# A change to a kernel

A Trainium2 kernel in raw Bass. Each change is traced through the code before it is run; then its result is given, and at the end why.

## The kernel

This version passes the check below. Parts that the changes do not touch are left out, as marked.

~~~python
from contextlib import ExitStack
import concourse.bass as bass
from concourse import mybir
ALU = mybir.AluOpType
ACT = mybir.ActivationFunctionType
F32 = mybir.dt.float32
BF16 = mybir.dt.bfloat16
I32 = mybir.dt.int32
AX = mybir.AxisListType.X
DVE = (mybir.EngineType.DVE,)
PE = (mybir.EngineType.PE,)
SP = (mybir.EngineType.SP,)
P = 128
U = 5
# ... lines 15 to 17 left out
def gps_layer(nc, x, src, dst, edge_weight, gnn_W, gnn_b, Wq, Wk, Wv, Wm, W1, W2, g1, b1, g2, b2,
              gate_w, gate_b, ew1, ew2, ew3, out):
    N, C = x.shape
    KC = C // P
    NT = -(-N // P)
    LAST = N - (NT - 1) * P
    TURNS = NT // U
    E = src.shape[0]
    GE = 25
    EP = N // GE
    NG = E // (EP * GE)
# ... lines 29 to 37 left out
    NE = gate_w.shape[1]
    EH = ew1.shape[2]
    EHC = EH // P
    ETILES = (2 * N + NE * (P - 1)) // P
# ... lines 42 to 53 stand in the diff
        def sem(name):
            return ctx.enter_context(nc.semaphore(name))
        xn = sb("xn", [P, NT, C])
        xnT = sb("xnT", [P, KC, NT * P])
# ... lines 58 to 61 left out
        iota = sb("iota", [P, P])
        iota1 = sb("iota1", [P, P])
        before = sb("before", [P, P])
        after = sb("after", [P, P])
# ... lines 66 to 80 left out
        values = sb("values", [P, U, KC, P + 1])
        KV = sb("KV", [P, KC, P + 1])
        KVd = sb("KVd", [P, KC, P + HPC])
        logits = sb("logits", [P, NT, NE])
        slots = sb("slots", [P, 2, NT], I32)
        slot_parts = sb("slot_parts", [P, 2, 2, NT], I32)
        token = sb("token", [P, NT, 2])
# ... lines 88 to 93 stand in the diff
        epsc = sb("epsc", [P, 1])
# ... lines 95 to 101 stand in the diff
        bin_f = sb("bin_f", [EP, NG * GE])
        piece = sb("piece", [EP, PIECES, NG * GE], BF16)
        in_bin = sb("in_bin", [EP, BINS, GE])
        count = sb("count", [EP, 1 + BINS * GE])
# ... lines 106 to 110 left out
        place_i = sb("place_i", [EP, 3, GE], I32)
# ... lines 112 to 116 left out
        pairs = [sb(f"pairs{h}", [1, 2, STEPS], I32) for h in range(2)]
        gather_i = [sb(f"gather_i{h}", [P, GT], I32) for h in range(2)]
# ... lines 119 to 121 left out
        hot = xn[:, :, :].rearrange("p t c -> p (t c)")[:, 0:STEPS * P].rearrange("p (k c) -> p k c", c=P)
        at = [NT * C]
        def ring(width, slots_=U, start=None):
            if start is not None:
                at[0] = start
            a = arena[:, at[0]:at[0] + slots_ * width].rearrange("p (s c) -> p s c", c=width)
            at[0] += slots_ * width
            return a
        tok = ring(C)
        feat = ring(C)
        neg = ring(C)
        wide = ring(2 * C)
        assert at[0] <= 2 * NT * C
        e_xT = ring(C, 2, 0)
        e_act = ring(EH, 2)
        e_hid = ring(EH, 2)
        e_y = ring(C, 2)
        e_space = xnT[:, :, :].rearrange("p k n -> p (k n)")
        slot_size = 2 * KC * EH + EHC * C
        e_slots = [arena[:, at[0] + s * slot_size:at[0] + (s + 1) * slot_size] for s in range(WS - 1)] + [e_space[:, 0:slot_size]]
        e_w1, e_w2, e_w3 = ([a[:, b:b + n] for a in e_slots]
                            for b, n in ((0, KC * EH), (KC * EH, KC * EH), (2 * KC * EH, EHC * C)))
        assert at[0] + (WS - 1) * slot_size <= 2 * NT * C
        e_x = e_space[:, slot_size:slot_size + WS * C].rearrange("p (s c) -> p s c", c=C)
# ... lines 146 to 151 stand in the diff
        n3 = ring(C)
# ... lines 153 to 161 stand in the diff
            for s in shape:
                n *= s
            a = arena[:, r_at[0]:r_at[0] + n]
            r_at[0] += n
# ... lines 166 to 169 left out
        bank = [psum[:, i * 512:(i + 1) * 512] for i in range(8)]
# ... lines 171 to 176 left out
        edges_loaded, weights_loaded, first_weights, zero_pad = sem("edges_loaded"), sem("weights_loaded"), sem("first_weights"), sem("zero_pad")
        consts_ready, var_ready, std_ready, xn_ready, xn_stored = sem("consts_ready"), sem("var_ready"), sem("std_ready"), sem("xn_ready"), sem("xn_stored")
        x_loaded = [sem(f"x_loaded{i}") for i in range(TURNS)]
        gnn_turned, gnnT_ready = sem("gnn_turned"), sem("gnnT_ready")
        ring_tok, ring_turned, ring_feat, ring_kept = sem("ring_tok"), sem("ring_turned"), sem("ring_feat"), sem("ring_kept")
        ring_kv, ring_v, ring_kexp, ring_k = sem("ring_kv"), sem("ring_v"), sem("ring_kexp"), sem("ring_k")
        kv_summed, kvd_ready = sem("kv_summed"), sem("kvd_ready")
        counts_ready, prefix_ready, record_ready, ordered_ready, list_ready = sem("counts_ready"), sem("prefix_ready"), sem("record_ready"), sem("ordered_ready"), sem("list_ready")
        hot_ready, met, flushed, group_added = sem("hot_ready"), sem("met"), sem("flushed"), sem("group_added")
        gathered = [[sem(f"gathered{h}_{q}") for q in range(GT // GC)] for h in range(2)]
        scaled, places_ready, slot_hot_ready = sem("scaled"), sem("places_ready"), sem("slot_hot_ready")
        x_back, x_base = sem("x_back"), sem("x_base")
        ring_q, ring_qneg, ring_qexp, ring_qelu = sem("ring_q"), sem("ring_qneg"), sem("ring_qexp"), sem("ring_qelu")
        ring_att, ring_msg, ring_msgT, ring_msgT_sb = sem("ring_att"), sem("ring_msg"), sem("ring_msgT"), sem("ring_msgT_sb")
        ring_mm, ring_n1, ring_n1T, ring_n1T_sb = sem("ring_mm"), sem("ring_n1"), sem("ring_n1T"), sem("ring_n1T_sb")
        ring_h, ring_h_sb, ring_h2, ring_h2_read = sem("ring_h"), sem("ring_h_sb"), sem("ring_h2"), sem("ring_h2_read")
        ring_nbr, ring_nbrT, ring_nbrT_sb, ring_gnn, ring_gnn_sb, ring_x1 = sem("ring_nbr"), sem("ring_nbrT"), sem("ring_nbrT_sb"), sem("ring_gnn"), sem("ring_gnn_sb"), sem("ring_x1")
        ring_n3, n3_stored, ring_n3T, ring_n3T_sb, ring_gate, logits_made = sem("ring_n3"), sem("n3_stored"), sem("ring_n3T"), sem("ring_n3T_sb"), sem("ring_gate"), sem("logits_made")
        ring_var = [sem(f"ring_var{n}") for n in range(3)]
        ring_std = [sem(f"ring_std{n}") for n in range(3)]
# ... lines 197 to 209 stand in the diff
            return t + 1
        def tile_of(a, i, j):
            return a[:].rearrange("p (a b) c -> p a b c", b=U)[:, bass.ds(i, 1), j, :].rearrange("p a c -> p (a c)")
        def xnT_of(k, i, j):
            return xnT[:, k, :].rearrange("p (a b c) -> p a b c", b=U, c=P)[:, bass.ds(i, 1), j, :].rearrange("p a c -> p (a c)")
        def edges_of(a, g):
            return a.rearrange("p (g c) -> p g c", c=GE)[:, bass.ds(g, 1), :].rearrange("p g c -> p (g c)")
# ... lines 217 to 221 left out
        def _(sp):
            sp.sem_inc(n3_stored, 16)
            for i in range(TURNS - 1):
                sp.dma_start(xn[:, i * U:(i + 1) * U, :], x_tiles[:, i * U:(i + 1) * U, :]).then_inc(x_loaded[i], 16)
            sp.dma_start(xn[:, NT - U:NT - 1, :], x_tiles[:, NT - U:NT - 1, :]).then_inc(x_loaded[TURNS - 1], 16)
            sp.wait_ge(zero_pad, 1)
            sp.dma_start(xn[0:LAST, NT - 1, :], x[(NT - 1) * P:N, :]).then_inc(x_loaded[TURNS - 1], 16)
            chunks = "(k p) n -> p k n"
            for a, b in ((gnn_raw[:, :, :], gnn_W), (wkv[:, :, 0:C], Wk), (wkv[:, :, C:2 * C], Wv)):
                sp.dma_start(a, b.rearrange(chunks, p=P)).then_inc(first_weights, 16)
            for a, b in ((src_i, src), (dst_i, dst), (wgt[:, :], edge_weight)):
                sp.dma_start(a, b.rearrange("(p c) -> p c", p=EP)).then_inc(edges_loaded, 16)
            loads = [(wq[:, :, :], Wq.rearrange(chunks, p=P)), (wm[:, :, :], Wm.rearrange(chunks, p=P)),
                     (w1[:, :, :], W1.rearrange(chunks, p=P)),
                     (w2[:, :, :], W2.rearrange(chunks, p=P)), (gw[:, :, :], gate_w.rearrange(chunks, p=P)),
                     (g2r[:, :], g2.rearrange("(a c) -> a c", a=1).to_broadcast([P, C])),
                     (bias_row[:, 0, :], b2.rearrange("(a c) -> a c", a=1).to_broadcast([P, C])),
                     (bias_row[:, 1, :], gnn_b.rearrange("(a c) -> a c", a=1).to_broadcast([P, C])),
                     (gate_row[:, :], gate_b.rearrange("(a c) -> a c", a=1).to_broadcast([P, NE]))]
            for a, b in loads:
                sp.dma_start(a, b).then_inc(weights_loaded, 16)
            with nc.allow_non_contiguous_dma(reason="two short columns"):
                for k in range(KC):
                    sp.dma_start(g1c[:, k:k + 1], g1[k * P:(k + 1) * P].rearrange("(p a) -> p a", a=1)).then_inc(weights_loaded, 16)
                    sp.dma_start(b1c[:, k:k + 1], b1[k * P:(k + 1) * P].rearrange("(p a) -> p a", a=1)).then_inc(weights_loaded, 16)
            sp.wait_ge(xn_ready, TURNS)
# ... lines 248 to 253 stand in the diff
                else:
# ... lines 255 to 261 stand in the diff
                for a, tiles, rest in ((x_again, x_tiles, x), (xn_again, xn_tiles, xn_rows)):
                    sp.dma_start(a[:, 0:U - 1, :], tiles[:, i * U:i * U + U - 1, :]).then_inc(x_back, 16)
                    if i < TURNS - 1:
                        sp.dma_start(a[:, U - 1, :], tiles[:, i * U + U - 1, :]).then_inc(x_back, 16)
                    else:
                        sp.dma_start(a[0:LAST, U - 1, :], rest[(NT - 1) * P:N, :]).then_inc(x_back, 16)
                if i >= 1:
                    store_n3(i - 1)
            store_n3(TURNS - 1)
            def e_owner(q, s):
                return nc.values_load(owner[0:1, :].rearrange("p (a b) -> p a b", b=WS)[:, bass.ds(q, 1), s], engines=SP,
                                   min_val=0, max_val=NE - 1,
                                   skip_runtime_bounds_check_because="it is a minimum with NE - 1 of a count")
            def e_load_weights(e, s, kinds):
                for w, b, k in kinds:
                    sp.dma_start(w[s].rearrange("p (k n) -> p k n", k=k),
                                 b.rearrange("e (k p) n -> e p k n", p=P)[bass.ds(e, 1), :, :, :].rearrange("e p k n -> (e p) k n"))\
                        .then_inc(e_weights[s], 16)
            up, down = ((e_w1, ew1, KC), (e_w2, ew2, KC)), ((e_w3, ew3, EHC),)
            sp.wait_ge(slots_ready, 1)
            sp.wait_ge(n3_stored, 16 + 16 * TURNS + 16)
            for s in range(WS):
                if s == WS - 1:
                    sp.wait_ge(tokens_ready, 1)
                e_load_weights(e_owner(0, s), s, up + down)
            with sp.Fori(1, ETILES // WS) as q:
                for s in range(WS):
                    n = q * WS + s
                    e = e_owner(q, s)
                    sp.wait_ge(e_h2, n - WS + 3)
                    sp.nop(nofuse=True)
                    e_load_weights(e, s, up)
# ... lines 294 to 317 stand in the diff
                act.wait_ge(var_ready, i + 1)
                act.activation(x_root[:, 0, own], x_stat[:, own, 7], ACT.Sqrt, bias=epsc[:, 0:1]).then_inc(std_ready, 1)
            def slot_hot(g, part=0, parts=1):
                own = slice(part * GE // parts, (part + 1) * GE // parts)
# ... lines 322 to 324 left out
                for c in range(own.start, own.stop):
                    act.activation(in_slot[:, c, :], iota[0:EP, :], ACT.Abs, bias=place_f[:, 0, c:c + 1])
# ... lines 327 to 330 left out
            def kv_rows(i):
                act.wait_ge(xn_ready, i + 1)
                for j in range(U):
                    act.wait_ge(ring_turned, free(i * U + j))
                    act.activation(tok[:, j, :], xn[:, i * U + j, :], ACT.Copy).then_inc(ring_tok, 1)
            def kv_features(i):
                for j in range(U):
                    t = i * U + j
                    act.wait_ge(ring_turned, ready(t))
                    act.wait_ge(ring_kept, free(t))
                    act.activation(feat[:, j, :], bank[j][:, 0:C], ACT.Copy).then_inc(ring_feat, 1)
# ... lines 342 to 349 left out
            act.activation(gnnT[:, :, :], bank[5][:, :].rearrange("p (k n) -> p k n", k=KC), ACT.Copy).then_inc(gnnT_ready, 1)
            for i in range(TURNS):
                if i + 1 < TURNS:
                    kv_rows(i + 1)
                for j in range(U):
                    act.wait_ge(ring_kv, ready(i * U + j))
# ... lines 356 to 358 left out
                    act.activation(values[:, j, :, 0:P], bank[j][:, C:2 * C].rearrange("p (m c) -> p m c", m=KC), ACT.Copy).then_inc(ring_v, 1)
# ... lines 360 to 387 left out
            act.wait_ge(group_added, NG)
            def q_exp(i, j):
                act.wait_ge(ring_qneg, ready(i * U + j))
                act.nop(nofuse=True)
                act.activation(neg[:, j, :], neg[:, j, :], ACT.Exp).then_inc(ring_qexp, 1)
            def copy_out(i, j, produced, b, to, done):
                act.wait_ge(produced, ready(i * U + j))
                act.nop(nofuse=True)
                act.activation(to, bank[b][:, 0:C], ACT.Copy).then_inc(done, 1)
# ... lines 397 to 402 left out
            def std(n, i, j):
                act.wait_ge(ring_var[n], ready(i * U + j))
                act.nop(nofuse=True)
                act.activation(stat[:, n, j, 8:9], stat[:, n, j, 7:8], ACT.Sqrt, bias=epsc[:, 0:1]).then_inc(ring_std[n], 1)
            def n1_turned(i, j):
                act.wait_ge(ring_n1T, ready(i * U + j))
# ... lines 409 to 413 left out
            def hidden(i, j):
                act.wait_ge(ring_h, ready(i * U + j))
# ... lines 416 to 442 left out
            with act.Fori(1, TURNS) as i:
                dense(i, i - 1)
            for j in range(U + 1):
                if j < U:
                    std(2, TURNS - 1, j)
                if j >= 1:
                    n3_turned(TURNS - 1, j - 1)
            act.wait_ge(logits_neg, 1)
            act.activation(logits[:, :, :], logits[:, :, :], ACT.Exp).then_inc(exp_ready, 1)
            for c in range(2):
                act.wait_ge(etiles_made, c + 1)
                act.activation(numbered[:, c, :, 0, :], in_etile[:, c, :, :], ACT.Copy, scale=token[:, 0, 0:1]).then_inc(row_numbers, 1)
            act.preload_act_table(ACT.Silu)
            with act.Fori(0, ETILES // 2) as i:
                for h in range(2):
                    n = 2 * i + h
                    act.wait_ge(e_h1, n + 3)
# ... lines 460 to 480 stand in the diff
            pool.memset(ones[:, :], 1.0)
            pool.memset(zero[:, :], 0.0)
            pool.memset(ident[:, :], 0.0)
            pool.memset(before[:, :], 1.0)
            pool.memset(after[:, :], 1.0)
            pool.memset(valid[:, :], 1.0)
            pool.memset(values[:, :, :, :], 1.0)
# ... lines 488 to 491 left out
            pool.affine_select(out=ident[:, :], in_=ident[:, :], compare_op=ALU.not_equal, fill=1.0, base=0,
                               pattern=[[-1, P]], channel_multiplier=1)
            pool.affine_select(out=before[:, :], in_=before[:, :], compare_op=ALU.is_gt, fill=0.0, base=0,
                               pattern=[[1, P]], channel_multiplier=-1)
            pool.affine_select(out=after[:, :], in_=after[:, :], compare_op=ALU.is_gt, fill=0.0, base=0,
                               pattern=[[-1, P]], channel_multiplier=1)
            pool.affine_select(out=valid[:, NT - 1:NT], in_=valid[:, NT - 1:NT], compare_op=ALU.is_gt, fill=0.0, base=LAST,
                               pattern=[[0, 1]], channel_multiplier=-1)
# ... lines 500 to 506 stand in the diff
                pool.wait_ge(list_ready, g + 1)
                if not first:
                    pool.wait_ge(group_added, g - 1)
                pool.nop(nofuse=True)
                for t in range(GT):
                    pool.indirect_dma_start(rows[h][:, t, :], None, xn_rows,
                                            bass.IndirectOffsetOnAxis(ap=gather_i[h][:, t:t + 1], axis=0)).then_inc(gathered[h][t // GC], 16)
            def keep_features(i):
                for j in range(U):
                    pool.wait_ge(ring_feat, ready(i * U + j))
# ... lines 517 to 521 left out
            with pool.Fori(0, TURNS - 1) as i:
# ... lines 523 to 526 left out
            keep_features(TURNS - 1)
# ... lines 528 to 537 left out
            def base(i):
# ... lines 539 to 542 left out
                for j in range(U):
                    pool.tensor_tensor(x_again[:, j, :], x_again[:, j, :], bias_row[:, 0, :], ALU.add)
                pool.drain()
                for j in range(U):
                    pool.tensor_tensor(x_again[:, j, :], x_again[:, j, :], xn_again[:, j, :], ALU.add)
                pool.drain()
                for j in range(U):
                    pool.wait_ge(ring_gnn_sb, ready(i * U + j))
                    pool.nop(nofuse=True)
                    pool.tensor_tensor(x_again[:, j, :], x_again[:, j, :], nbr[:, j, :], ALU.add).then_inc(x_base, 1)
                pool.drain()
            pool.wait_ge(group_added, NG)
            with pool.Fori(0, TURNS) as i:
                base(i)
            for c in range(2):
                pool.wait_ge(etiles_made, c + 1)
                pool.tensor_tensor(numbered[:, c, :, 1, :], in_etile[:, c, :, :],
                                   token[:, :, 1].unsqueeze(2).to_broadcast([P, NT, ETILES]), ALU.mult).then_inc(tile_numbers, 1)
            def e_gather(s):
                pool.indirect_dma_start(e_x[:, s, :], None, n3_rows, bass.IndirectOffsetOnAxis(ap=e_at[:, s:s + 1], axis=0))\
                    .then_inc(e_rows[s], 16)
            pool.wait_ge(tokens_ready, 1)
            pool.wait_ge(n3_stored, 16 + 16 * TURNS + 16)
            pool.tensor_copy(e_at[:, :], token_of[:, 0:WS])
# ... lines 567 to 578 stand in the diff
                    pool.nop(nofuse=True)
# ... lines 580 to 603 stand in the diff
                      ring_nbrT, ring_gnn, ring_n3T):
                pe.sem_inc(s, U)
            for s in (e_turned, e_h1, e_h2, e_out):
                pe.sem_inc(s, 2)
# ... lines 608 to 632 left out
            def kv_turn(i):
                for j in range(U):
                    pe.wait_ge(ring_tok, ready(i * U + j))
# ... lines 636 to 640 left out
            for i in range(TURNS):
# ... lines 642 to 648 left out
                for j in range(U):
                    pe.wait_ge(ring_feat, ready(i * U + j))
# ... lines 651 to 659 left out
                for j in range(U):
                    t = i * U + j
                    pe.wait_ge(ring_k, ready(t))
                    tokens = P if t < NT - 1 else LAST
# ... lines 664 to 705 left out
            pe.wait_ge(group_added, NG)
            def query(i, j):
                pe.wait_ge(ring_h2_read, free(i * U + j))
                pe.wait_ge(ring_kept, ready(i * U + j))
# ... lines 710 to 715 left out
            def turn_nbr(i, j):
                pe.wait_ge(ring_nbr, ready(i * U + j))
                pe.nop(nofuse=True)
                turn(j, nbr, 5 + j % 2).then_inc(ring_nbrT, 1)
            def project_nbr(i, j):
                pe.wait_ge(ring_nbrT_sb, ready(i * U + j))
# ... lines 722 to 727 left out
            def attend(i, j):
                pe.wait_ge(ring_qelu, ready(i * U + j))
# ... lines 730 to 734 left out
            def turn_msg(i, j):
                pe.wait_ge(ring_msg, ready(i * U + j))
                pe.nop(nofuse=True)
                turn(j, tok).then_inc(ring_msgT, 1)
            def merge(i, j):
                pe.wait_ge(ring_msgT_sb, ready(i * U + j))
                pe.nop(nofuse=True)
                project(j, wm, C).then_inc(ring_mm, 1)
            def turn_n1(i, j):
                pe.wait_ge(ring_n1, ready(i * U + j))
                pe.nop(nofuse=True)
                turn(j, tok).then_inc(ring_n1T, 1)
            def hidden(i, j):
                pe.wait_ge(ring_n1T_sb, ready(i * U + j))
# ... lines 749 to 755 left out
            def hidden_down(i, j):
                pe.wait_ge(ring_h_sb, ready(i * U + j))
# ... lines 758 to 762 left out
            def turn_n3(i, j):
                pe.wait_ge(ring_n3, ready(i * U + j))
                pe.nop(nofuse=True)
                turn(j, n3, 5 + j % 2).then_inc(ring_n3T, 1)
            def gate(i, j):
                pe.wait_ge(ring_n3T_sb, ready(i * U + j))
# ... lines 769 to 801 left out
            with pe.Fori(1, TURNS) as i:
                dense(i, i - 1)
            for step, j in ((turn_n3, 0), (turn_n3, 1), (gate, 0), (turn_n3, 2), (gate, 1), (turn_n3, 3), (gate, 2),
                            (turn_n3, 4), (gate, 3), (gate, 4)):
                step(TURNS - 1, j)
# ... lines 807 to 809 left out
            for c in range(2):
                for s in (places_made, row_numbers, tile_numbers):
                    pe.wait_ge(s, c + 1)
                for t in range(NT):
                    tokens = P if t < NT - 1 else LAST
                    last = pe.matmul(bank[6][:, 0:2 * ETILES], in_place[0:tokens, c, t, :],
# ... lines 816 to 821 stand in the diff
                pe.wait_ge(e_feat, n + 1)
                pe.nop(nofuse=True)
                for k in range(KC):
                    last = pe.transpose(bank[4 + h][:, k * P:(k + 1) * P], e_x[:, s, k * P:(k + 1) * P], ident[:, :])
# ... lines 826 to 838 left out
            def e_down(n, s):
                h = s % 2
                pe.wait_ge(e_hidden, n + 3)
                pe.wait_ge(e_out_sb, n + 1)
# ... lines 843 to 850 left out
            with pe.Fori(0, ETILES // WS - 1) as q:
                for s in range(WS):
                    e_up(q * WS + s + 1, q + (s + 1) // WS, (s + 1) % WS)
                    e_turn(q * WS + s + 2, q + (s + 2) // WS, (s + 2) % WS)
                    e_down(q * WS + s, s)
            q = ETILES // WS - 1
            for s in range(WS):
                if s + 1 < WS:
                    e_up(q * WS + s + 1, q, s + 1)
                if s + 2 < WS:
                    e_turn(q * WS + s + 2, q, s + 2)
                e_down(q * WS + s, s)
        @block.vector
        def _(dve):
# ... lines 865 to 871 stand in the diff
            for i in range(TURNS + 1):
                if i < TURNS:
                    dve.wait_ge(x_loaded[i], 16 if i < TURNS - 1 else 32)
                    for t in range(i * U, (i + 1) * U):
                        dve.bn_stats(x_stat[:, t, 0:6], xn[:, t, :])
# ... lines 877 to 880 left out
                if i >= 1:
# ... lines 882 to 885 left out
                    for t in range((i - 1) * U, i * U):
                        last = dve.tensor_scalar(xn[:, t, :], xn[:, t, :], x_stat[:, t, 6:7], x_root[:, 1, t:t + 1],
                                                 ALU.subtract, ALU.mult)
                    last.then_inc(xn_ready, 1)
            def count_bins(g):
                dve.tensor_tensor(in_bin[:, :, :], edges_of(bin_f[:, :], g).unsqueeze(1).to_broadcast([EP, BINS, GE]),
                                  iota[0:EP, 0:BINS].unsqueeze(2).to_broadcast([EP, BINS, GE]), ALU.is_equal)
                dve.drain()
                flat = in_bin[:, :, :].rearrange("p b c -> p (b c)")
                dve.tensor_tensor_scan(count[:, 1:1 + BINS * GE], flat, flat, 0.0, ALU.add, ALU.max).then_inc(counts_ready, 1)
            def find_places(g):
# ... lines 897 to 912 left out
                dve.tensor_scalar(place_f[:, 0, :], place_i[:, 2, :], -1.0, None, ALU.mult).then_inc(places_ready, 1)
# ... lines 914 to 943 left out
            def make_hot(h):
                for s in range(STEPS // SU):
                    own = slice(s * SU, (s + 1) * SU)
                    dve.tensor_tensor(hot[:, own, :], iota1[:, :].unsqueeze(1).to_broadcast([P, SU, P]),
                                      node[h][:, own].unsqueeze(2).to_broadcast([P, SU, P]), ALU.is_equal).then_inc(hot_ready, 1)
# ... lines 949 to 968 left out
            def keys(i):
                for j in range(U):
                    dve.wait_ge(ring_kexp, ready(i * U + j))
                    dve.scalar_tensor_tensor(wide[:, j, 0:C], bank[j][:, 0:C], 0.0, neg[:, j, :], ALU.max, ALU.add).then_inc(ring_k, 1)
# ... lines 973 to 999 left out
            dve.wait_ge(kv_summed, TURNS)
# ... lines 1001 to 1011 left out
            dve.wait_ge(ring_tok, ready(NT - 1))
# ... lines 1013 to 1019 left out
            def queries(i):
                for j in range(U + 2):
                    if j < U:
                        dve.wait_ge(ring_q, ready(i * U + j))
                        dve.nop(nofuse=True)
                        dve.tensor_scalar(neg[:, j, :], bank[j][:, 0:C], 0.0, None, ALU.min).then_inc(ring_qneg, 1)
                    if j >= 2:
                        t = j - 2
                        dve.wait_ge(ring_qexp, ready(i * U + t))
                        dve.nop(nofuse=True)
                        dve.scalar_tensor_tensor(wide[:, t, 0:C], bank[t][:, 0:C], 0.0, neg[:, t, :], ALU.max, ALU.add).then_inc(ring_qelu, 1)
            def messages(i):
                for j in range(U + 2):
# ... lines 1033 to 1046 left out
                    if j < U:
                        dve.wait_ge(ring_att, ready(i * U + j))
# ... lines 1049 to 1053 left out
            def layer_norm(n, i, produced, source, result):
                for j in range(U + 2):
                    if j < U:
                        if produced is not None:
                            dve.wait_ge(produced, ready(i * U + j))
                            dve.nop(nofuse=True)
                        dve.bn_stats(stat[:, n, j, 0:6], source(j))
                    if 1 <= j < U + 1:
                        dve.wait_ge(ring_std[n], ready(i * U + j - 1))
# ... lines 1063 to 1079 left out
            def residual(i):
                def result(j):
# ... lines 1082 to 1085 left out
                    if j >= 2:
# ... lines 1087 to 1089 left out
                        dve.scalar_tensor_tensor(tile_of(xn, i, t), tok[:, t, :], stat[:, 1, t, 9:10], x_again[:, t, :], ALU.mult, ALU.add)\
                            .then_inc(ring_x1, 1)
                return result
            def last_norm_and_gate(i):
# ... lines 1094 to 1097 left out
                x1 = lambda j: tile_of(xn, i, j)
# ... lines 1099 to 1101 left out
                dve.tensor_tensor(logits[:, :, :].rearrange("p (a b) e -> p a b e", b=U)[:, bass.ds(i, 1), :, :]
                                  .rearrange("p a b e -> p (a b) e"),
                                  bank[7][:, 0:U * NE].rearrange("p (b e) -> p b e", b=U),
                                  gate_row[:, :].unsqueeze(1).to_broadcast([P, U, NE]), ALU.add).then_inc(logits_made, 1)
# ... lines 1106 to 1128 left out
            dve.tensor_tensor(logits[:, :, :], logits[:, :, :], wide_of(top), ALU.subtract).then_inc(logits_neg, 1)
            dve.wait_ge(exp_ready, 1)
            dve.tensor_reduce(total, logits[:, :, :], AX, ALU.add)
# ... lines 1132 to 1134 left out
            dve.tensor_tensor(logits[:, :, :], logits[:, :, :], wide_of(total), ALU.mult)
            dve.drain()
            for c, chosen in ((0, hot1), (1, hot2)):
                dve.tensor_reduce(gates[:, c, :], logits[:, :, :], AX, ALU.max)
                dve.drain()
                dve.tensor_tensor(cand, logits[:, :, :], wide_of(gates[:, c, :]), ALU.not_equal)
                dve.drain()
                dve.scalar_tensor_tensor(cand, cand, float(NE), iota_e, ALU.mult, ALU.add)
# ... lines 1143 to 1147 left out
                if c == 0:
                    dve.scalar_tensor_tensor(logits[:, :, :], hot1, -2.0, logits[:, :, :], ALU.mult, ALU.add)
                    dve.drain()
            dve.tensor_tensor(total, gates[:, 0, :], gates[:, 1, :], ALU.add)
            dve.drain()
            dve.reciprocal(total, total)
# ... lines 1154 to 1159 stand in the diff
            dve.tensor_tensor(cand, hot1, hot2, ALU.add)
            dve.drain()
            dve.tensor_tensor(taken, cand.rearrange(by_expert), valid[:, :].unsqueeze(1).to_broadcast([P, NE, NT]), ALU.mult)
            dve.memset(run[:, 0:1], 0.0)
            dve.drain()
            flat = taken.rearrange("p e t -> p (e t)")
            dve.tensor_tensor_scan(run[:, 1:1 + NE * NT], flat, flat, 0.0, ALU.add, ALU.max)
# ... lines 1167 to 1169 left out
            dve.tensor_tensor(tiny[:, 0, 0:NE], end, begin, ALU.subtract).then_inc(choice_counts, 1)
            dve.wait_ge(choice_prefix, 1)
            tiles_i = routing(NE, dt=I32)
            dve.tensor_scalar(tiles_i, bank[7][:, 32:32 + NE], float(P - 1), None, ALU.add)
# ... lines 1174 to 1178 left out
            dve.tensor_tensor_scan(tiny[:, 2, 0:NE], tiny[:, 1, 0:NE], tiny[:, 1, 0:NE], 0.0, ALU.add, ALU.max)
            dve.drain()
            dve.tensor_tensor(tiny[:, 3, 0:NE], tiny[:, 2, 0:NE], tiny[:, 1, 0:NE], ALU.subtract)
            dve.drain()
            dve.scalar_tensor_tensor(tiny[:, 3, 0:NE], tiny[:, 3, 0:NE], float(P), begin, ALU.mult, ALU.subtract)
# ... lines 1184 to 1189 left out
            for c, chosen in ((0, hot1), (1, hot2)):
                dve.tensor_tensor(taken, spot, chosen.rearrange(by_expert), ALU.mult)
                dve.drain()
                dve.tensor_reduce(first, taken.rearrange("p e t -> p t e"), AX, ALU.add)
                dve.drain()
                dve.tensor_copy(slots[:, c, :], first)
                dve.drain()
            over = routing(ETILES, NE)
            dve.tensor_tensor(over[0:1], tiny[0:1, 2, 0:NE].unsqueeze(1).to_broadcast([1, ETILES, NE]),
                              iota[0:1, 0:ETILES].unsqueeze(2).to_broadcast([1, ETILES, NE]), ALU.is_le)
            dve.drain()
            last_of = routing(ETILES)
            dve.tensor_reduce(last_of[0:1], over[0:1], AX, ALU.add)
            dve.drain()
            dve.tensor_scalar(last_of[0:1], last_of[0:1], float(NE - 1), None, ALU.min)
# ... lines 1205 to 1207 left out
            dve.tensor_scalar(slot_parts[:, 0, :, :], slots[:, :, :], P - 1, None, ALU.bitwise_and)
            dve.tensor_scalar(slot_parts[:, 1, :, :], slots[:, :, :], 7, None, ALU.arith_shift_right)
            dve.drain()
            for part, to, n, done in ((1, in_etile, ETILES, etiles_made), (0, in_place, P, places_made)):
# ... lines 1212 to 1224 stand in the diff
                dve.nop(nofuse=True)
                dve.tensor_copy(e_xT[:, h, :], bank[4 + h][:, 0:C]).then_inc(e_feat, 1)
            def e_gated(n, h):
                dve.wait_ge(e_silu, n + 3)
                dve.wait_ge(e_h2, n + 3)
                dve.wait_ge(e_out, n + 1)
                dve.nop(nofuse=True)
                dve.tensor_tensor(e_hid[:, h, :], bank[2 + h][:, :], e_act[:, h, :], ALU.mult).then_inc(e_hidden, 1)
# ... lines 1233 to 1241 stand in the diff
            for h in range(2):
                e_gated(h + 1, 1 - h)
                e_feature(h + 2, h)
                e_result(h, None, h)
            with dve.Fori(1, ETILES // 2 - 1) as i:
                for h in range(2):
                    e_gated(2 * i + h + 1, 1 - h)
                    e_feature(2 * i + h + 2, h)
                    e_result(2 * i + h, i, h)
# ... lines 1251 to 1272 stand in the diff
_OUTS = [((3125, 256), 'float32')]
def kernel(**inputs):
    import numpy as _np
    import concourse.bacc as _bacc
# ... lines 1277 to 1280 left out
    for name in _INS:
        a = _np.ascontiguousarray(inputs[name])
        arrays[f"in_{name}_dram"] = a
        args.append(nc.dram_tensor(f"in_{name}_dram", a.shape, _mybir.dt.from_np(a.dtype), kind="ExternalInput").ap())
    for i, (shape, dtype) in enumerate(_OUTS):
        dt = _mybir.dt.from_np(_np.dtype(dtype))
        args.append(nc.dram_tensor(f"out_{i}_dram", shape, dt, kind="ExternalOutput").ap())
# ... lines 1288 to 1290 left out
~~~

## The check

Each version is built for the chip and then run in the instruction-level simulator with its race detector on. The run must end, and the outputs must be finite and agree with the reference within bounds. A version can fail by a data race, a semaphore race, a deadlock, NaN or inf, wrong values, a read of memory that it has not written, or a refusal by the build. The simulator fills memory that was never written with NaN and refuses most reads of bytes that still belong to an earlier tile. The race detector takes semaphore waits and drains, with what follows from them, as order. Queue order serves between TensorE's matmuls and transposes, except in the row-tile case below; on another engine it does not order a compute instruction's write after an earlier compute instruction's read, whatever the distance. It also counts as data races, when nothing orders them, two engines on one PSUM bank and 32-partition quadrant, reads included; two matmuls from different row tiles of one tiling mode into one bank and quadrant; and two Pool instructions in which different Q7 cores both read or both write the same 16 partitions, the cores being counted from each operand's start partition. A wait on an engine's compute instruction covers its earlier compute instructions. Most reads of SBUF or PSUM bytes last written under another tensor's name are refused, padding included.

## Change 1, to the kernel above

~~~diff
--- before.py
+++ after.py
@@ -42,12 +42,11 @@
     HD = C // HEADS
     HPC = P // HD
     WS = 4
-    DT = 6
     assert NT == U * TURNS and EP * GE * NG == E and STEPS % SU == 0 and ETILES % WS == 0
-    assert NG % 2 == 1 and (NT - 1) % DT == 0
+    assert NG % 2 == 1
     xn_rows = nc.dram_tensor("xn_rows", [N, C], F32).ap()
     n3_rows = nc.dram_tensor("n3_rows", [N, C], F32).ap()
-    expert_rows = nc.dram_tensor("expert_rows", [ETILES * P, C], F32).ap()
+    sum_rows = nc.dram_tensor("sum_rows", [N + P, C], F32).ap()
     with ExitStack() as ctx:
         def sb(name, shape, dt=F32):
             return ctx.enter_context(nc.sbuf_tensor(name, shape, dt))
@@ -88,6 +87,8 @@
         token_tile = sb("token_tile", [P, ETILES])
         token_of = sb("token_of", [P, ETILES], I32)
         e_at = sb("e_at", [P, WS], I32)
+        back_to = sb("back_to", [P, 2], I32)
+        spare_row = sb("spare_row", [P, 1])
         gates = sb("gates", [P, 2, NT])
         owner = sb("owner", [1, ETILES], I32)
         tiny = sb("tiny", [P, 8, 32])
@@ -95,7 +96,6 @@
         x_stat = sb("x_stat", [P, NT, 8])
         x_root = sb("x_root", [P, 2, NT])
         stat = sb("stat", [P, 3, U, 10])
-        s_at = sb("s_at", [P, DT, 2], I32)
         edge_i = sb("edge_i", [EP, 3, NG * GE], I32)
         src_i, dst_i, part_i = edge_i[:, 0, :], edge_i[:, 1, :], edge_i[:, 2, :]
         wgt = sb("wgt", [EP, NG * GE])
@@ -146,6 +146,12 @@
         in_place = agg[:, :, :].rearrange("p t c -> p (t c)")[:, 0:NT * P].bitcast(BF16).rearrange("p (a t s) -> p a t s", a=2, s=P)
         in_etile = e_space[:, 0:NT * ETILES].bitcast(BF16).rearrange("p (a t n) -> p a t n", a=2, n=ETILES)
         numbered = e_space[:, NT * ETILES:3 * NT * ETILES].bitcast(BF16).rearrange("p (a t b n) -> p a t b n", a=2, b=2, n=ETILES)
+        spare = values[:, :, :, :].rearrange("p u k c -> p (u k c)")
+        back_at = spare[:, 0:ETILES].bitcast(I32)
+        unused, slot_gate = spare[:, ETILES:2 * ETILES], spare[:, 2 * ETILES:3 * ETILES]
+        gate_rest = spare[:, 3 * ETILES:3 * ETILES + 2 * NT].rearrange("p (a t) -> p a t", a=2)
+        gate_piece = spare[:, 3 * ETILES + 2 * NT:3 * ETILES + 5 * NT].bitcast(BF16).rearrange("p (a n t) -> p a n t", a=2, n=3)
+        gated = xn[:, :, :].rearrange("p t c -> p (t c)")[:, 0:3 * NT * ETILES].bitcast(BF16).rearrange("p (a t b n) -> p a t b n", a=2, b=3, n=ETILES)
         x_again = ring(C, U, 0)
         nbr = ring(C)
         xn_again = ring(C)
@@ -153,9 +159,6 @@
         nbrT = ring(C, 2)
         n3T = ring(C, 2)
         assert at[0] <= NT * C
-        c_y1 = ring(C, DT, 0)
-        c_y2 = ring(C, DT)
-        c_out = ring(C, DT)
         r_at = [0]
         def routing(*shape, dt=F32):
             n = 1
@@ -197,13 +200,12 @@
         logits_neg, exp_ready, choice_counts, choice_prefix, slots_ready = sem("logits_neg"), sem("exp_ready"), sem("choice_counts"), sem("choice_prefix"), sem("slots_ready")
         etiles_made, row_numbers, tile_numbers = sem("etiles_made"), sem("row_numbers"), sem("tile_numbers")
         places_made, tokens_summed, tokens_ready = sem("places_made"), sem("tokens_summed"), sem("tokens_ready")
-        s_copied = sem("s_copied")
         e_weights = [sem(f"e_weights{s}") for s in range(WS)]
         e_rows = [sem(f"e_rows{s}") for s in range(WS)]
         e_turned, e_feat, e_h1, e_h2, e_silu, e_hidden, e_out, e_out_sb = (
             sem("e_turned"), sem("e_feat"), sem("e_h1"), sem("e_h2"), sem("e_silu"), sem("e_hidden"), sem("e_out"), sem("e_out_sb"))
-        e_stored = [sem("e_stored0"), sem("e_stored1")]
-        y_gathered, y_summed, y_stored = [sem(f"y_gathered{n}") for n in range(DT)], sem("y_summed"), [sem(f"y_stored{n}") for n in range(DT)]
+        e_added = sem("e_added")
+        x1_stored, gates_made, gates_summed, gates_ready, out_written = sem("x1_stored"), sem("gates_made"), sem("gates_summed"), sem("gates_ready"), sem("out_written")
         def ready(t):
             return t + 1 + U
         def free(t):
@@ -248,6 +250,12 @@
             sp.dma_start(xn_rows[0:(NT - 1) * P, :].rearrange("(t p) c -> p t c", p=P), xn[:, 0:NT - 1, :]).then_inc(xn_stored, 16)
             sp.dma_start(xn_rows[(NT - 1) * P:N, :], xn[0:LAST, NT - 1, :]).then_inc(xn_stored, 16)
             def store_n3(i):
+                sp.wait_ge(ring_x1, ready(i * U + U - 1))
+                if i < TURNS - 1:
+                    sp.dma_start(sum_tiles[:, i * U:(i + 1) * U, :], xn[:, i * U:(i + 1) * U, :]).then_inc(x1_stored, 16)
+                else:
+                    sp.dma_start(sum_tiles[:, i * U:NT - 1, :], xn[:, i * U:NT - 1, :]).then_inc(x1_stored, 16)
+                    sp.dma_start(sum_rows[(NT - 1) * P:N, :], xn[0:LAST, NT - 1, :]).then_inc(x1_stored, 16)
                 sp.wait_ge(ring_n3, ready(i * U + U - 1))
                 if i < TURNS - 1:
                     sp.dma_start(n3_tiles[:, i * U:(i + 1) * U, :], n3[:, :, :]).then_inc(n3_stored, 16)
@@ -255,7 +263,7 @@
                     sp.dma_start(n3_tiles[:, i * U:NT - 1, :], n3[:, 0:U - 1, :]).then_inc(n3_stored, 16)
                     sp.dma_start(n3_rows[(NT - 1) * P:N, :], n3[0:LAST, U - 1, :]).then_inc(n3_stored, 16)
             sp.wait_ge(group_added, NG)
-            xn_tiles, n3_tiles = (a[0:(NT - 1) * P, :].rearrange("(t p) c -> p t c", p=P) for a in (xn_rows, n3_rows))
+            xn_tiles, n3_tiles, sum_tiles = (a[0:(NT - 1) * P, :].rearrange("(t p) c -> p t c", p=P) for a in (xn_rows, n3_rows, sum_rows))
             for i in range(TURNS):
                 if i >= 1:
                     sp.wait_ge(ring_x1, ready(i * U - 1))
@@ -294,24 +302,20 @@
                     sp.wait_ge(e_out, n - WS + 3)
                     sp.nop(nofuse=True)
                     e_load_weights(e, s, down)
-            with sp.Fori(0, (NT - 1) // DT) as i:
-                for n in range(DT):
-                    sp.wait_ge(y_summed, i * DT + n + 1 + DT)
-                    sp.nop(nofuse=True)
-                    sp.dma_start(out[0:(NT - 1) * P, :].rearrange("(a b p) c -> a b p c", b=DT, p=P)[bass.ds(i, 1), n, :, :]
-                                 .rearrange("a p c -> (a p) c"), c_out[:, n, :]).then_inc(y_stored[n], 16)
-            sp.wait_ge(y_summed, NT + DT)
-            sp.dma_start(out[(NT - 1) * P:N, :], c_out[0:LAST, 0, :]).then_inc(y_stored[0], 16)
-            for n in range(DT):
-                sp.wait_ge(y_stored[n], 16 + 16 * (NT - 1) // DT + (16 if n == 0 else 0))
+            body = (NT - 1) * P
+            rest = "n c -> (n c)"
+            sp.wait_ge(e_added, 16 + 16 * ETILES)
+            sp.dma_start(out[0:body, :].rearrange("(p t) c -> p (t c)", p=P),
+                         sum_rows[0:body, :].rearrange("(p t) c -> p (t c)", p=P)).then_inc(out_written, 16)
+            sp.dma_start(out[body:N, :].rearrange(rest).rearrange("(a b) -> a b", a=16),
+                         sum_rows[body:N, :].rearrange(rest).rearrange("(a b) -> a b", a=16)).then_inc(out_written, 16)
+            sp.wait_ge(out_written, 32)
         @block.scalar
         def _(act):
             for s in (ring_tok, ring_feat, ring_v, ring_kexp, ring_qexp, ring_msgT_sb, ring_n1T_sb,
                       ring_h_sb, ring_nbrT_sb, ring_gnn_sb, ring_n3T_sb, *ring_std):
                 act.sem_inc(s, U)
             act.sem_inc(e_silu, 2)
-            for n in range(DT):
-                act.sem_inc(y_stored[n], 16)
             act.wait_ge(consts_ready, 1)
             def x_roots(i):
                 own = slice(i * U, (i + 1) * U)
@@ -460,21 +464,11 @@
                     act.wait_ge(e_hidden, n + 1)
                     act.nop(nofuse=True)
                     act.activation(e_act[:, h, :], bank[h][:, :], ACT.Silu).then_inc(e_silu, 1)
-            def at_slots(n, tile):
-                act.activation(s_at[:, n, :], tile, ACT.Copy).then_inc(s_copied, 1)
-            for n in range(DT):
-                at_slots(n, slots[:, :, n])
-            with act.Fori(1, (NT - 1) // DT) as i:
-                for n in range(DT):
-                    act.wait_ge(y_gathered[n], 32 * i)
-                    act.nop(nofuse=True)
-                    at_slots(n, slots[:, :, 0:NT - 1].rearrange("p c (a b) -> p c a b", b=DT)[:, :, bass.ds(i, 1), n].rearrange("p c a -> p (c a)"))
-            act.wait_ge(y_gathered[0], 32 * (NT - 1) // DT)
-            at_slots(0, slots[:, :, NT - 1])
         @block.gpsimd
         def _(pool):
             for s in (ring_kept, ring_nbr):
                 pool.sem_inc(s, U)
+            pool.sem_inc(e_added, 16)
             pool.memset(xn[:, NT - 1, :], 0.0)
             pool.drain().then_inc(zero_pad, 1)
             pool.memset(epsc[:, :], LN_EPS)
@@ -500,7 +494,8 @@
             pool.iota(iota1[:, :], [[1, P]], base=1, channel_multiplier=0, allow_small_or_imprecise_dtypes=True)
             pool.iota(iota[:, :], [[1, P]], base=0, channel_multiplier=0, allow_small_or_imprecise_dtypes=True)
             pool.iota(token[:, :, 0], [[0, NT]], base=0, channel_multiplier=1, allow_small_or_imprecise_dtypes=True)
-            pool.iota(token[:, :, 1], [[1, NT]], base=0, channel_multiplier=0, allow_small_or_imprecise_dtypes=True)
+            pool.iota(token[:, :, 1], [[1, NT]], base=1, channel_multiplier=0, allow_small_or_imprecise_dtypes=True)
+            pool.iota(spare_row[:, :], [[0, 1]], base=N + P, channel_multiplier=1, allow_small_or_imprecise_dtypes=True)
             pool.iota(boundary[:, :], [[P, STEPS]], base=0, channel_multiplier=-P, allow_small_or_imprecise_dtypes=True)
             pool.drain().then_inc(consts_ready, 1)
             def gather(g, h, first):
@@ -567,12 +562,17 @@
             pool.drain()
             for s in range(WS):
                 e_gather(s)
-            def e_store(q, s):
+            pool.wait_ge(x1_stored, 16 * TURNS + 16)
+            def e_add(q, s):
                 h = s % 2
+                pool.wait_ge(e_added, 16 * WS * q + 16 * s + 16)
+                pool.nop(nofuse=True)
+                pool.tensor_copy(back_to[:, h:h + 1], back_at[:, :].rearrange("p (a b) -> p a b", b=WS)[:, bass.ds(q, 1), s])
+                pool.drain()
                 pool.wait_ge(e_out_sb, q * WS + s + 3)
                 pool.nop(nofuse=True)
-                pool.dma_start(expert_rows.rearrange("(a b p) c -> a b p c", b=WS, p=P)[bass.ds(q, 1), s, :, :]
-                               .rearrange("a p c -> (a p) c"), e_y[:, h, :]).then_inc(e_stored[h], 16)
+                pool.indirect_dma_start(sum_rows, bass.IndirectOffsetOnAxis(ap=back_to[:, h:h + 1], axis=0), e_y[:, h, :], None,
+                                        compute_op=ALU.add).then_inc(e_added, 16)
             with pool.Fori(0, ETILES // WS - 1) as q:
                 for s in range(WS):
                     pool.wait_ge(e_turned, q * WS + s + 3)
@@ -580,24 +580,9 @@
                     pool.tensor_copy(e_at[:, s:s + 1], token_of[:, :].rearrange("p (a b) -> p a b", b=WS)[:, bass.ds(q + 1, 1), s])
                     pool.drain()
                     e_gather(s)
-                    e_store(q, s)
+                    e_add(q, s)
             for s in range(WS):
-                e_store(ETILES // WS - 1, s)
-            def collect(n, rows_n):
-                for c, y in ((0, c_y1), (1, c_y2)):
-                    pool.indirect_dma_start(y[0:rows_n, n, :], None, expert_rows,
-                                            bass.IndirectOffsetOnAxis(ap=s_at[0:rows_n, n, c:c + 1], axis=0)).then_inc(y_gathered[n], 16)
-            for h in range(2):
-                pool.wait_ge(e_stored[h], 16 * ETILES // 2)
-            with pool.Fori(0, (NT - 1) // DT) as i:
-                for n in range(DT):
-                    pool.wait_ge(s_copied, i * DT + n + 1)
-                    pool.wait_ge(y_summed, i * DT + n + 1)
-                    pool.nop(nofuse=True)
-                    collect(n, P)
-            pool.wait_ge(s_copied, NT)
-            pool.wait_ge(y_summed, NT)
-            collect(0, LAST)
+                e_add(ETILES // WS - 1, s)
         @block.tensor
         def _(pe):
             for s in (ring_turned, ring_kv, ring_q, ring_att, ring_msgT, ring_mm, ring_n1T, ring_h, ring_h2,
@@ -816,6 +801,14 @@
                                      numbered[0:tokens, c, t, :, :].rearrange("p b n -> p (b n)"),
                                      start=(c == 0 and t == 0), stop=(c == 1 and t == NT - 1))
             last.then_inc(tokens_summed, 1)
+            for c in range(2):
+                pe.wait_ge(gates_made, 3 * c + 3)
+                for t in range(NT):
+                    tokens = P if t < NT - 1 else LAST
+                    last = pe.matmul(bank[7][:, 64:64 + 3 * ETILES], in_place[0:tokens, c, t, :],
+                                     gated[0:tokens, c, t, :, :].rearrange("p b n -> p (b n)"),
+                                     start=(c == 0 and t == 0), stop=(c == 1 and t == NT - 1))
+            last.then_inc(gates_summed, 1)
             def e_turn(n, q, s):
                 h = s % 2
                 pe.wait_ge(e_rows[s], 16 * q + 16)
@@ -865,7 +858,6 @@
             for s in (ring_k, ring_qneg, ring_qelu, ring_msg, ring_n1, ring_h2_read, ring_x1, ring_n3, *ring_var):
                 dve.sem_inc(s, U)
             dve.sem_inc(logits_made, 1)
-            dve.sem_inc(y_summed, DT)
             dve.sem_inc(flushed, BANKS)
             for s in (e_feat, e_hidden, e_out_sb):
                 dve.sem_inc(s, 2)
@@ -1154,6 +1146,14 @@
             dve.drain()
             for c in range(2):
                 dve.tensor_tensor(gates[:, c, :], gates[:, c, :], total, ALU.mult)
+            dve.drain()
+            dve.tensor_copy(gate_rest[:, :, :], gates[:, :, :])
+            for n in range(3):
+                dve.drain()
+                dve.tensor_copy(gate_piece[:, :, n, :], gate_rest[:, :, :])
+                if n < 2:
+                    dve.drain()
+                    dve.tensor_tensor(gate_rest[:, :, :], gate_rest[:, :, :], gate_piece[:, :, n, :], ALU.subtract)
             taken = routing(NE, NT)
             run = routing(1 + NE * NT)
             by_expert = "p t e -> p e t"
@@ -1212,13 +1212,31 @@
                 for c in range(2):
                     dve.tensor_tensor(to[:, c, :, :], slot_parts[:, part, c, :].unsqueeze(2).to_broadcast([P, NT, n]),
                                       iota[:, 0:n].unsqueeze(1).to_broadcast([P, NT, n]), ALU.is_equal).then_inc(done, 1)
+            def gated_slots(c):
+                for n in range(3):
+                    dve.tensor_tensor(gated[:, c, :, n, :], in_etile[:, c, :, :],
+                                      gate_piece[:, c, n, :].unsqueeze(2).to_broadcast([P, NT, ETILES]), ALU.mult).then_inc(gates_made, 1)
+            dve.wait_ge(x1_stored, 16 * TURNS + 16)
+            dve.drain()
+            gated_slots(0)
             dve.wait_ge(tokens_summed, 1)
-            dve.tensor_copy(token_tile[:, :], bank[6][:, ETILES:2 * ETILES])
-            dve.drain()
-            dve.scalar_tensor_tensor(token_of[:, :], token_tile[:, :], float(P), bank[6][:, 0:ETILES], ALU.mult, ALU.add)
+            dve.tensor_scalar(token_tile[:, :], bank[6][:, ETILES:2 * ETILES], -1.0, None, ALU.add)
+            dve.drain()
+            dve.scalar_tensor_tensor(token_tile[:, :], token_tile[:, :], float(P), bank[6][:, 0:ETILES], ALU.mult, ALU.add)
+            dve.drain()
+            dve.tensor_scalar(token_of[:, :], token_tile[:, :], 0.0, None, ALU.max)
             dve.drain().then_inc(tokens_ready, 1)
-            def dense_of(a, i, n):
-                return a[:, 0:NT - 1, :].rearrange("p (a b) c -> p a b c", b=DT)[:, bass.ds(i, 1), n, :].rearrange("p a c -> p (a c)")
+            gated_slots(1)
+            dve.tensor_scalar(unused[:, :], token_tile[:, :], 0.0, None, ALU.is_lt)
+            dve.drain()
+            dve.scalar_tensor_tensor(back_at[:, :], unused[:, :], spare_row[:, 0:1], token_tile[:, :], ALU.mult, ALU.add)
+            dve.wait_ge(gates_summed, 1)
+            summed = bank[7][:, 64:64 + 3 * ETILES].rearrange("p (b n) -> p b n", b=3)
+            dve.tensor_copy(slot_gate[:, :], summed[:, 2, :])
+            for n in (1, 0):
+                dve.drain()
+                dve.tensor_tensor(slot_gate[:, :], summed[:, n, :], slot_gate[:, :], ALU.add)
+            dve.drain()
             def e_feature(n, h):
                 dve.wait_ge(e_turned, n + 3)
                 dve.wait_ge(e_h2, n + 1)
@@ -1233,9 +1251,11 @@
             def e_result(n, n_half, h):
                 dve.wait_ge(e_out, n + 3)
                 if n_half is not None:
-                    dve.wait_ge(e_stored[h], 16 * n_half)
+                    dve.wait_ge(e_added, 32 * n_half + 16 * h)
                 dve.nop(nofuse=True)
-                dve.tensor_copy(e_y[:, h, :], bank[6 + h][:, 0:C]).then_inc(e_out_sb, 1)
+                gate_of = (slot_gate[:, n:n + 1] if isinstance(n, int) else
+                           slot_gate[:, :].rearrange("p (a b) -> p a b", b=2)[:, bass.ds(n_half, 1), h])
+                dve.tensor_scalar(e_y[:, h, :], bank[6 + h][:, 0:C], gate_of, None, ALU.mult).then_inc(e_out_sb, 1)
             e_feature(0, 0)
             e_gated(0, 0)
             e_feature(1, 1)
@@ -1251,22 +1271,6 @@
             e_gated(ETILES - 1, 1)
             e_result(ETILES - 2, ETILES // 2 - 1, 0)
             e_result(ETILES - 1, ETILES // 2 - 1, 1)
-            def combine(n, rows_n, x1, g_1, g_2):
-                dve.scalar_tensor_tensor(c_out[0:rows_n, n, :], c_y1[0:rows_n, n, :], g_1, x1, ALU.mult, ALU.add)
-                dve.drain()
-                dve.scalar_tensor_tensor(c_out[0:rows_n, n, :], c_y2[0:rows_n, n, :], g_2, c_out[0:rows_n, n, :], ALU.mult, ALU.add)\
-                    .then_inc(y_summed, 1)
-            def gate_of(c, i, n):
-                return gates[:, c, 0:NT - 1].rearrange("p (a b) -> p a b", b=DT)[:, bass.ds(i, 1), n]
-            with dve.Fori(0, (NT - 1) // DT) as i:
-                for n in range(DT):
-                    dve.wait_ge(y_gathered[n], 32 * i + 32)
-                    dve.wait_ge(y_stored[n], 16 * i + 16)
-                    dve.nop(nofuse=True)
-                    combine(n, P, dense_of(xn, i, n), gate_of(0, i, n), gate_of(1, i, n))
-            dve.wait_ge(y_gathered[0], 32 * ((NT - 1) // DT) + 32)
-            dve.wait_ge(y_stored[0], 16 * (NT - 1) // DT + 16)
-            combine(0, LAST, xn[0:LAST, NT - 1, :], gates[0:LAST, 0, NT - 1:NT], gates[0:LAST, 1, NT - 1:NT])
 _INS = ['x', 'src', 'dst', 'edge_weight', 'L0_gnn_W', 'L0_gnn_b', 'L0_mix_Wq', 'L0_mix_Wk', 'L0_mix_Wv', 'L0_mix_Wm',
         'L0_mix_W1', 'L0_mix_W2', 'L0_mix_g1', 'L0_mix_b1', 'L0_mix_g2', 'L0_mix_b2', 'L0_ffn_gate_w', 'L0_ffn_gate_b',
         'L0_ffn_w1', 'L0_ffn_w2', 'L0_ffn_w3']
~~~

### Trace

1. Hunks in the diff's order.
 - Constants and DRAM: `DT` and `expert_rows` go; `sum_rows` [N+P, C] comes.
 - SBUF: `back_to` [P,2] I32 and `spare_row` [P,1] come; `s_at` goes.
 - Views: `spare` over `values` (`back_at`, `unused`, `slot_gate`, `gate_rest`, `gate_piece`) and `gated` over `xn`; the `c_*` rings go.
 - Semaphores: `s_copied`, `e_stored`, `y_*` go; `e_added`, `x1_stored`, `gates_made`, `gates_summed`, `gates_ready`, `out_written` come.
 - SP: `store_n3` also stores x1 into `sum_rows`; the tail copies `sum_rows` to `out`.
 - ACT: the `at_slots` block goes.
 - Pool: `iota` for `token` gets base 1, `spare_row` is filled, `e_store` becomes the accumulating `e_add`, `collect` goes.
 - PE: a second summing product into `bank[7]` columns 64 on.
 - DVE: gate pieces, `gated_slots`, new `token_of` arithmetic, `back_at`, `slot_gate`, gated `e_result`; `combine` goes.

2. Numbers. N=3125 and C=256 give KC=2, NT=25, LAST=53, TURNS=5. `bank[h][:, :]` into `e_act[:, h, :]` gives EH=512. NE is not printed; NE=8 gives ETILES=(6250+1016)//128=56, a multiple of 4. These are the numbers used below.

3. Do the views fit? `values` holds 5*2*129=1290 words per partition. `gate_piece` ends at 168+125=293, and its 75 words are 150 bf16 = 2*3*25. `gated` takes 3*25*56=4200 of `xn`'s 6400 words, 8400 bf16 = 2*3*25*56. `bank[7]` columns 64..231 are below 512. All fit. The older readers of `values` are the KV matmuls, and DVE has passed `dve.wait_ge(kv_summed, TURNS)`.

4. Is `xn` overwritten before x1 is safe? `x1_stored` gets 16 in each of four turns and 32 in the last, 96 in all. DVE waits for `16 * TURNS + 16` = 96, then drains, which also covers its own last-norm reads. This closes.

5. Are the destination indices right? An unused slot sums to row 0 and tile 0, so `token_tile` = -1*128 = -128. `token_of` becomes 0 and `unused` becomes 1. `back_at` = 3253+p-128 = 3125+p, at most 3252, inside the 3253 rows. A used slot gets its token. Indices within one add are unique: spare rows differ by p, and one tile serves one expert, which has a token once.
 The spare rows 3125..3252 have no printed writer before the adds. An accumulating DMA reads its destination, so those reads meet unwritten DRAM. `out` takes only rows 0..3124. Whether the simulator refuses that read is not settled by the printed lines, but it would occur late, after the first expert output.

6. Counts of `e_added`. It starts at 16. Add n waits for 16n+16, so the adds run one after another, as the Trainium skill's DMA page requires for accumulates on shared bytes. `e_result(n)` waits `32 * n_half + 16 * h` = 16n, meaning that add n-2 is complete, so reuse of `e_y` is ordered. The final 16+16*56=912 is reached. `back_to` is rewritten only after the preceding adds. No stall here.

7. Can PE and DVE block each other? `gated_slots(0)` raises `gates_made` to 3, then DVE waits `tokens_summed`, which PE posts without needing `gates_made`. Then `gated_slots(1)` raises it to 6, PE finishes, and DVE gets `gates_summed`. No cycle.
 Bank 7 is next used by `e_down(1)`, which waits for `e_hidden` from DVE, issued after the drained `slot_gate` sums. Closed.

8. Where does `in_etile` live, and how long must it survive? `in_etile = e_space[:, 0:NT * ETILES]` is words 0..1399 of `xnT`; its c=1 half is words 700..1399. The weight slots are `[e_space[:, 0:slot_size]]` for s=3, with slot_size = 2*2*512+4*256 = 3072. So `e_w1[3]` covers words 0..1023 and `e_w2[3]` covers 1024..2047. Both halves of `in_etile` lie under slot 3.
 SP guards that slot with one wait: `if s == WS - 1: sp.wait_ge(tokens_ready, 1)`, followed by `e_load_weights(e_owner(0, s), s, up + down)`.

9. When does DVE last read `in_etile`? The order is `gated_slots(0)`, the wait on `tokens_summed`, the token arithmetic, `dve.drain().then_inc(tokens_ready, 1)`, and then `gated_slots(1)`. That call reads `in_etile[:, 1, :, :]`, words 700..1399, three times. It stands after the increment that releases SP.
 Does another SP wait hold the load? Before it stand `slots_ready` and `n3_stored`, both reached earlier. `gates_made` is waited on only by PE. Nothing orders the load of words 700..2047 after these reads. The old version's DVE read no `in_etile` after `tokens_ready`. The weight DMA therefore writes bytes that DVE may still be reading: a data race.
 Changing NE moves the bounds slightly, but the half stays inside 3072 words.

10. Is `back_at` ready when Pool reads it? `e_add(0, 0)` does `pool.tensor_copy(back_to[:, h:h + 1], back_at...)` before `pool.wait_ge(e_out_sb, ...)`. The waits in front are `tokens_ready`, `n3_stored`, `x1_stored`, `e_turned` >= 3 and `e_added` >= 16.
 DVE writes `back_at` after `tokens_ready` and after the last `gates_made`. `e_turned` 3 follows PE's gate matmuls, which depend on `gates_made` 6, but that covers only DVE instructions up to `gated_slots(1)`, not the two behind it. PE then turns tile 0 without any DVE result later than that: `e_turn(0)` sits ahead of the first feature copy, which needs it. So the first read of `back_at` is unordered with its write as well, a second data race. Later adds are covered through the feature and output chain.

11. The tail: `body` = 3072 rows as 128 by 24*256, and 53*256=13568 = 16*848 for the rest. `out_written` reaches 32. `gate_of` gives a [P,1] SBUF scalar in fp32 beside one PSUM input, legal on VectorE. `tensor_tensor` for `slot_gate` has one PSUM input. These close.

12. Weighing. The earliest fault is step 9: slot 3's weight load is released by `tokens_ready` while `gated_slots(1)` still has to read the same bytes. The missing order exists on every schedule. Step 10 is a second fault of the same kind, met slightly later. The unwritten spare rows of step 5 come later and are less certain. The forecast is a data race reported on the `xnT` bytes shared by `in_etile` and weight slot 3.

Verdict before the run: it fails with a data race (chance of passing: 4 in 100).

### Result

The version failed with a data race.

~~~text
RaceCondition: Single-core race (core 0)
WRITE(xnT) without proper synchronization with prior op READ(xnT) which is DVE instruction #1489, but this WRITE is only synchronized with DVE instructions through #1487. The current op is SDMA packets on HWDGE queue of SP (qSPDynamicHW) engines 0,1,2,3,4,5,6,7,8,9,10,11,12,13,14,15 (#68 on engine 0).
Prior Instruction I-12764 : DVE TensorTensor out=[dt.bfloat16@xn_set+4864:[[12800, 128], [192, 25], [1, 64]]] in=[dt.bfloat16@xnT_set+1600:[[12800, 128], [1, 1600]], dt.bfloat16@values_set+584:[[2580, 128], [1, 25], [0, 64]]] op=AluOpType.mult  update:S[gates_made]++1
Current Instruction I-169 :  SP DMACopy out=[dt.float32@xnT_set:[[6400, 128], [512, 2], [1, 512]], R64[SP_bcreg0_lo:SP_bcreg0_hi]] in=[dt.float32@in_L0_ffn_w1_dram_set:R[SP_tmp_167][[512, 128], [65536, 2], [1, 512]], R64[SP_bcreg0_lo:SP_bcreg0_hi]] queue=qSPDynamicHW mode=Copy oob_is_err=True cce_op=AluOpType.bypass single_packet=False ant_dge_precooked=True  update:S[e_weights3]+=16
~~~

## Trying a fix

Step 9: the SP write of in_L0_ffn_w1 (e_weights3) into xnT is ordered through DVE #1487; #1489 is gated_slots(1) with n=1, reading xnT+1600 (ETILES=64). Releasing tokens_ready after the drained back_at write also cures step 10, since Pool waits on it.

~~~diff
--- before.py
+++ after.py
@@ -1226,9 +1226,9 @@
             dve.drain()
             dve.tensor_scalar(token_of[:, :], token_tile[:, :], 0.0, None, ALU.max)
-            dve.drain().then_inc(tokens_ready, 1)
             gated_slots(1)
             dve.tensor_scalar(unused[:, :], token_tile[:, :], 0.0, None, ALU.is_lt)
             dve.drain()
             dve.scalar_tensor_tensor(back_at[:, :], unused[:, :], spare_row[:, 0:1], token_tile[:, :], ALU.mult, ALU.add)
+            dve.drain().then_inc(tokens_ready, 1)
             dve.wait_ge(gates_summed, 1)
             summed = bank[7][:, 64:64 + 3 * ETILES].rearrange("p (b n) -> p b n", b=3)
~~~

The drain now covers all in_etile reads, token_of and back_at before SP or Pool is released. Nothing between the old and new place waits, so no cycle arises: PE needs only gates_made for its second sum, and its count is unchanged. The remaining risk is the first fault's shadow: spare rows 3125 to 3252 of sum_rows are still read unwritten by the accumulating DMA, which the check may refuse. Chance of passing: 66 in 100.

The patched version stopped with an error in the simulator.

~~~text
RuntimeError: Attempt to update semaphore #211 e_added in software dma but it must start at 0 and instead its value is 16
~~~

### A second try, on top of the first

The first try's race is gone; the run now stops at a fault it hid. The message names e_added at 16 in a software DMA: `pool.sem_inc(e_added, 16)` precedes the first `e_add`, while the Trainium skill's DMA page asks for 0 at a semaphore's first DMA use. The change added that line. Without it every count falls by 16: add n waits for 16n, `e_result(n)` for 16n-16 (adds 0 to n-2), and SP for 16*ETILES. `n_half` is at least 1 where it is used, so no count is negative. The other printed Pool gather, `e_rows`, has no such start. The same add also reads spare rows 3125 to 3252 of `sum_rows`, which no printed line writes (step 5); one store fills them from finished x1, and both `x1_stored` waits rise to 112.

~~~diff
--- before.py
+++ after.py
@@ -257,4 +257,5 @@
                     sp.dma_start(sum_tiles[:, i * U:NT - 1, :], xn[:, i * U:NT - 1, :]).then_inc(x1_stored, 16)
                     sp.dma_start(sum_rows[(NT - 1) * P:N, :], xn[0:LAST, NT - 1, :]).then_inc(x1_stored, 16)
+                    sp.dma_start(sum_rows[N:N + P, :], xn[:, 0, :]).then_inc(x1_stored, 16)
                 sp.wait_ge(ring_n3, ready(i * U + U - 1))
                 if i < TURNS - 1:
@@ -305,5 +306,5 @@
             body = (NT - 1) * P
             rest = "n c -> (n c)"
-            sp.wait_ge(e_added, 16 + 16 * ETILES)
+            sp.wait_ge(e_added, 16 * ETILES)
             sp.dma_start(out[0:body, :].rearrange("(p t) c -> p (t c)", p=P),
                          sum_rows[0:body, :].rearrange("(p t) c -> p (t c)", p=P)).then_inc(out_written, 16)
@@ -469,5 +470,4 @@
             for s in (ring_kept, ring_nbr):
                 pool.sem_inc(s, U)
-            pool.sem_inc(e_added, 16)
             pool.memset(xn[:, NT - 1, :], 0.0)
             pool.drain().then_inc(zero_pad, 1)
@@ -563,8 +563,8 @@
             for s in range(WS):
                 e_gather(s)
-            pool.wait_ge(x1_stored, 16 * TURNS + 16)
+            pool.wait_ge(x1_stored, 16 * TURNS + 32)
             def e_add(q, s):
                 h = s % 2
-                pool.wait_ge(e_added, 16 * WS * q + 16 * s + 16)
+                pool.wait_ge(e_added, 16 * WS * q + 16 * s)
                 pool.nop(nofuse=True)
                 pool.tensor_copy(back_to[:, h:h + 1], back_at[:, :].rearrange("p (a b) -> p a b", b=WS)[:, bass.ds(q, 1), s])
@@ -1217,5 +1217,5 @@
                     dve.tensor_tensor(gated[:, c, :, n, :], in_etile[:, c, :, :],
                                       gate_piece[:, c, n, :].unsqueeze(2).to_broadcast([P, NT, ETILES]), ALU.mult).then_inc(gates_made, 1)
-            dve.wait_ge(x1_stored, 16 * TURNS + 16)
+            dve.wait_ge(x1_stored, 16 * TURNS + 32)
             dve.drain()
             gated_slots(0)
@@ -1252,5 +1252,5 @@
                 dve.wait_ge(e_out, n + 3)
                 if n_half is not None:
-                    dve.wait_ge(e_added, 32 * n_half + 16 * h)
+                    dve.wait_ge(e_added, 32 * n_half + 16 * h - 16)
                 dve.nop(nofuse=True)
                 gate_of = (slot_gate[:, n:n + 1] if isinstance(n, int) else
~~~

e_added now starts at 0 and each add still waits for all earlier ones, so the increments remain ordered and e_y is reused only after its add. The first wait is for 0 and passes. The new store reads xn before the raised DVE wait lets gated overwrite it. What remains is a later fault in the expert loop or the final copy that neither run reached; the counts recount cleanly, so passing is likely. Chance of passing: 82 in 100.

The patched version passed the check.

The run confirms that the race and the refused start of `e_added` are cured; the patched version was not run on a chip. The spare-row store was not tested alone, so its need is unproven. Holding back `tokens_ready` adds order: Pool's first gathers can no longer overlap `gated_slots(1)`. A wait by SP on `gates_made` and one by Pool on the unused `gates_ready`, which DVE would raise behind the drained `back_at` write, would be narrower. "The other printed Pool gather" is false: `gathered` is raised by one too.

## Why change 1 failed

The check's rule decides the race: a DMA may write bytes that another engine reads only after a wait that covers the read. In the passing kernel the printed readers of `in_etile` finish before `tokens_summed`, hence before `tokens_ready`, so SP's one wait was enough.

The Trainium skill, in its architecture overview, calls unsynchronised access to one memory by independent engines a real hazard, so a chip could read weights as slot marks and get wrong gates (not run).

The fault that stopped the first try is a refusal by the simulator, not a race: a semaphore that a software DMA raises may not be given a head start by another instruction. `n3_stored` does start at 16, but its DMAs are issued from SP, not from Pool.

The trace in hindsight. The forecast was right, and steps 8 and 9 decided it by the real cause. The assumed NE=8 is false: 64 tiles follow from NE = 16, (6250+2032)//128.

- Step 2: "56" is 64.
- Step 3: "293" is 192+125=317; "4200" is 4800 and "8400" is 9600; "64..231" is 64..255.
- Step 6: "16+16*56=912" is 1040. It found no stall, but took "It starts at 16" as harmless; the simulator refuses that start, as the first try's run showed.
- Steps 8 and 9: "0..1399" is 0..1599; "700..1399" is 800..1599; "700..2047" as the overlapped load is 800..1599 of slot 3. The fault stands.

Step 10's `back_at` race is sound in the code, though no run reported it; the patched version closes it by the later `tokens_ready`. Step 5's doubt stays open: the first try's run stopped with an error about `e_added`, and the patched version fills the spare rows before the adds.

To carry over. When a change adds a late read of a buffer whose bytes are reloaded under another view, check that some wait in front of the reload covers the new read; a wait on an increment that stands before the read does not. When it turns a semaphore over to a software DMA, check that the semaphore starts at 0.
